# A change to a kernel

A Trainium2 kernel in Tile for eight cores. Each change is traced through the code before it is run; then its result is given, and at the end why.

## The inputs

From the reference program:

~~~python
kernel_name = 'mk_xattn_seq_d1_seqx_r8_48d724'
~~~

The reference program's inputs, by name, type and shape, before any split over the cores:

~~~text
x: bfloat16 [8, 256, 128]
ctx_768: bfloat16 [8, 1601, 96]
L0_xattn_wq1: bfloat16 [128, 1024]
L0_xattn_wk1: bfloat16 [128, 1024]
L0_xattn_wv1: bfloat16 [128, 1024]
L0_xattn_wo1: bfloat16 [1024, 128]
L0_xattn_bo1: bfloat16 [128]
L0_xattn_g1: bfloat16 [128]
L0_xattn_b1: bfloat16 [128]
L0_xattn_wq2: bfloat16 [128, 1024]
L0_xattn_wk2: bfloat16 [96, 1024]
L0_xattn_wv2: bfloat16 [96, 1024]
L0_xattn_wo2: bfloat16 [1024, 128]
L0_xattn_bo2: bfloat16 [128]
L0_xattn_g2: bfloat16 [128]
L0_xattn_b2: bfloat16 [128]
L0_xattn_w_ff1: bfloat16 [128, 1024]
L0_xattn_b_ff1: bfloat16 [1024]
L0_xattn_w_ff2: bfloat16 [512, 128]
L0_xattn_b_ff2: bfloat16 [128]
L0_xattn_g3: bfloat16 [128]
L0_xattn_b3: bfloat16 [128]
~~~

## The kernel

This version passes the check below.

~~~python
from concourse import bass, mybir
BF = mybir.dt.bfloat16
F32 = mybir.dt.float32
I32 = mybir.dt.int32
ACTF = mybir.ActivationFunctionType
OP = mybir.AluOpType
AX = mybir.AxisListType
ET = mybir.EngineType
ALL = ("core_a", "core_b", "hbm")
def input_shard_spec():
    return {"x": (ALL, None, None), "ctx_768": (ALL, None, None)}
def kernel(tc, ins, outs):
    nc = tc.nc
    out = outs[0]
    W = {k[len("L0_xattn_"):]: v for k, v in ins.items() if k.startswith("L0_xattn_")}
    x_d = ins["x"][0, :, :]
    c_d = ins["ctx_768"][0, :, :]
    with (
        tc.sbuf_pool(name="const", bufs=1) as cp,
        tc.sbuf_pool(name="work", bufs=3) as wp,
    ):
        def ct(shape, dt, name):
            return cp.tile(shape, dt, name=name)
        x_sb = ct([128, 2, 128], BF, "x_sb")
        vt1 = ct([128, 128], BF, "vt1")
        vta = ct([128, 128], BF, "vta")
        vtb = ct([128, 128], BF, "vtb")
        ident = ct([128, 128], BF, "ident")
        zw = ct([128, 512], BF, "zw")
        wq1 = ct([128, 1024], BF, "wq1")
        wk1 = ct([128, 1024], BF, "wk1")
        wv1 = ct([128, 1024], BF, "wv1")
        wv2 = ct([96, 1024], BF, "wv2")
        wo1 = ct([128, 8, 128], BF, "wo1")
        wo2 = ct([128, 8, 128], BF, "wo2")
        wf1 = ct([128, 1024], BF, "wf1")
        wf2 = ct([128, 4, 128], BF, "wf2")
        cst = ct([128, 13, 96], BF, "cst")
        ones = ct([128, 1], F32, "ones")
        gd = ct([128, 64], F32, "gd")
        gd2 = ct([128, 64], F32, "gd2")
        cnt = ct([128, 1], F32, "cnt")
        cnti = ct([1, 1], I32, "cnti")
        neg_half = ct([128, 2], F32, "neg_half")
        vcol1 = ct([128, 2], F32, "vcol1")
        vcol2 = ct([128, 2], F32, "vcol2")
        vcol3 = ct([128, 2], F32, "vcol3")
        rall = ct([128, 2, 2, 16], F32, "rall")
        hT = ct([128, 256], BF, "hT")
        qT1 = ct([128, 2, 8, 128], BF, "qT1")
        kT1 = ct([128, 8, 256], BF, "kT1")
        v1 = ct([128, 2, 16, 65], BF, "v1")
        condT = ct([96, 13, 124], BF, "condT")
        wqT = ct([128, 8, 128], BF, "wqT")
        wkT = ct([128, 8, 96], BF, "wkT")
        A = ct([128, 16, 96], BF, "A")
        V2 = ct([128, 13, 16, 65], BF, "V2")
        x1 = ct([128, 2, 128], F32, "x1")
        x2 = ct([128, 2, 128], F32, "x2")
        h2T = ct([128, 2, 128], BF, "h2T")
        h3T = ct([128, 2, 128], BF, "h3T")
        QT = ct([96, 2, 16, 128], BF, "QT")
        oT = ct([128, 2, 8, 128], BF, "oT")
        y = ct([128, 2, 128], BF, "y")
        every = ct([128, 8, 256], BF, "every")
        on_s = [ct([128, 1024], BF, f"on_s{t}") for t in range(2)]
        on_x = [ct([128, 1024], BF, f"on_x{t}") for t in range(2)]
        ident32 = ct([128, 128], F32, "ident32")
        ge0 = ct([128, 512], F32, "ge0")
        ge1 = ct([128, 512], F32, "ge1")
        Av = A[:].rearrange("p (a b) c -> p a b c", b=2)
        nc.vector.memset(vt1[:], 0.0)
        nc.sync.dma_start(out=x_sb[:], in_=x_d.rearrange("(p t) d -> p t d", t=2))
        h0, h1 = slice(0, 512), slice(512, 1024)
        nc.sync.dma_start(out=wq1[:, h0], in_=W["wq1"][:, h0])
        nc.sync.dma_start(out=wk1[:, h0], in_=W["wk1"][:, h0])
        nc.sync.dma_start(out=vt1[0:1, :], in_=W["g1"][:].unsqueeze(0))
        nc.sync.dma_start(out=vt1[1:2, :], in_=W["b1"][:].unsqueeze(0))
        nc.sync.dma_start(out=wq1[:, h1], in_=W["wq1"][:, h1])
        nc.sync.dma_start(out=wk1[:, h1], in_=W["wk1"][:, h1])
        nc.sync.dma_start(out=wv1[:], in_=W["wv1"][:, :])
        nc.sync.dma_start(out=cst[0:123, :, :], in_=c_d[0:1599, :].rearrange("(p c) d -> p c d", c=13))
        nc.sync.dma_start(out=cst[123:124, 0:2, :], in_=c_d[1599:1601, :].unsqueeze(0))
        nc.sync.dma_start_transpose(out=wkT[:], in_=W["wk2"][:, :])
        nc.sync.dma_start_transpose(out=wqT[:], in_=W["wq2"][:, :])
        nc.sync.dma_start(out=wo1[:], in_=W["wo1"][:, :].rearrange("(c p) d -> p c d", p=128))
        nc.sync.dma_start(out=wv2[:], in_=W["wv2"][:, :])
        nc.sync.dma_start(out=wo2[:], in_=W["wo2"][:, :].rearrange("(c p) d -> p c d", p=128))
        nc.sync.dma_start(out=wf1[:], in_=W["w_ff1"][:, :])
        nc.sync.dma_start(out=wf2[:], in_=W["w_ff2"][:, :].rearrange("(c p) d -> p c d", p=128))
        nc.vector.memset(zw[:], 0.0)
        nc.vector.memset(vta[:], 0.0)
        nc.vector.memset(vtb[:], 0.0)
        nc.gpsimd.memset(neg_half[:], -0.5)
        nc.gpsimd.memset(ident[:], 0.0)
        nc.gpsimd.affine_select(out=ident[:], in_=ident[:], compare_op=OP.not_equal, fill=1.0,
                                base=0, pattern=[[-1, 128]], channel_multiplier=1)
        nc.gpsimd.memset(condT[:, 2:13, 123:124], 0.0)
        nc.gpsimd.memset(v1[:, :, :, 64:65], 1.0)
        nc.gpsimd.memset(ones[:], 1.0)
        def sel(rows, r):
            return ident[0:rows, r:r + 1].to_broadcast([rows, 128])
        P = {}
        def tile_of(tag, shape, dt, name):
            return P[tag].tile(list(shape), dt, name=name, tag=tag)
        def acc(name, shape=(128, 512), dt=F32):
            return tile_of("acc", shape, dt, name)
        def misc(name, shape=(128, 512), dt=F32):
            return tile_of("misc", shape, dt, name)
        def sct(name, shape=(128, 2, 512), dt=F32):
            return tile_of("sc", shape, dt, name)
        def sct_bf(name, shape=None, dt=None):
            return sct(name, (128, 2, 1024), BF)[:, 0, :]
        def ccopy(eng, o, i):
            if eng == "a":
                nc.scalar.copy(o, i)
            else:
                nc.vector.tensor_copy(o, i)
        def ln_stats(src, mv):
            st = wp.tile([128, 6], F32, name="bnst")
            nc.vector.bn_stats(out=st[:], in_=src)
            nc.vector.bn_aggr(out=mv, in_=st[:])
        def ln_rstd(var, rs, n):
            ve = wp.tile([128, 2], F32, name="ve")
            nc.vector.tensor_scalar(out=ve[:, 0:n], in0=var, scalar1=1e-5, scalar2=None, op0=OP.add)
            nc.gpsimd.tensor_tensor(out=rs, in0=ve[:, 0:n], in1=neg_half[:, 0:n], op=OP.pow)
        def ln_norm(src, mean, rs):
            nrm = wp.tile([128, 128], BF, name="nrm")
            nc.vector.tensor_scalar(out=nrm[:], in0=src, scalar1=mean, scalar2=rs, op0=OP.subtract, op1=OP.mult)
            return nrm
        def ln_T(nrm, vc, hT_out, ptile, eng="v"):
            pt = ptile("pt", (128, 128), BF)
            nc.tensor.transpose(pt[:], nrm[:], ident[:])
            if eng == "a":
                nc.scalar.activation(hT_out, pt[:], ACTF.Identity, bias=vc[:, 1:2], scale=vc[:, 0:1])
                return
            nc.vector.tensor_scalar(out=hT_out, in0=pt[:], scalar1=vc[:, 0:1], scalar2=vc[:, 1:2],
                                    op0=OP.mult, op1=OP.add)
        def ln_a(src):
            mv = wp.tile([128, 2], F32, name="mv")
            rs = wp.tile([128, 1], F32, name="rs")
            ln_stats(src, mv[:])
            ln_rstd(mv[:, 1:2], rs[:], 1)
            return src, mv, rs
        def ln_b(st, vc, hT_out, ptile):
            src, mv, rs = st
            nrm = ln_norm(src, mv[:, 0:1], rs[:])
            ln_T(nrm, vc, hT_out, ptile)
        def cond_T(c0, n, eng, ptile):
            pc = ptile("pc", (96, 1024), BF)
            for i in range(n):
                rows = 124 if c0 + i < 2 else 123
                nc.tensor.transpose(pc[:, i * 124:i * 124 + rows], cst[0:rows, c0 + i, :], ident[0:rows, 0:rows])
            pcv = pc[:, 0:n * 124].rearrange("p (a b) -> p a b", b=124)
            if c0 < 2:
                ccopy(eng, condT[:, c0:2, :], pcv[:, 0:2 - c0, :])
            c1 = max(c0, 2)
            ccopy(eng, condT[:, c1:c0 + n, 0:123], pcv[:, c1 - c0:n, 0:123])
        v2_done = set()
        deferred = []
        def v2_chunk(j, c, eng, ptile):
            pb = ptile("pv2")
            nc.tensor.matmul(pb[0:124, :], lhsT=condT[:, c, :], rhs=wv2[:, j * 512:(j + 1) * 512], start=True, stop=True)
            def evac():
                ccopy(eng, V2[0:124, c, 8 * j:8 * j + 8, 0:64], pb[0:124, :].rearrange("p (h d) -> p h d", d=64))
                v2_done.add((j, c))
            if eng == "a":
                deferred.append(evac)
            else:
                evac()
        def flush():
            while deferred:
                deferred.pop(0)()
        def a_build(p0, par, eng, ptile):
            pa = ptile("pa")
            for i in range(4):
                nc.tensor.matmul(pa[:, i * 96:(i + 1) * 96], lhsT=wqT[par * 64:(par + 1) * 64, p0 + i, :],
                                 rhs=wkT[par * 64:(par + 1) * 64, p0 + i, :], start=True, stop=True)
            ccopy(eng, Av[:, p0:p0 + 4, par, :], pa[:, 0:384].rearrange("p (a c) -> p a c", c=96))
        def k_proj(g, eng, ptile):
            pq = ptile("pk")
            for i in range(2):
                nc.tensor.matmul(pq[:, i * 256:(i + 1) * 256], lhsT=wk1[:, (2 * g + i) * 128:(2 * g + i + 1) * 128], rhs=hT[:], start=True, stop=True)
            ccopy(eng, kT1[:, 2 * g:2 * g + 2, :].rearrange("p a b -> p (a b)"), pq[:])
        def q_proj(t, j, eng, ptile):
            pq = ptile("pq")
            for i in range(4):
                nc.tensor.matmul(pq[:, i * 128:(i + 1) * 128], lhsT=wq1[:, (4 * j + i) * 128:(4 * j + i + 1) * 128],
                                 rhs=hT[:, t * 128:(t + 1) * 128], start=True, stop=True)
            ccopy(eng, qT1[:, t, 4 * j:4 * j + 4, :].rearrange("p a b -> p (a b)"), pq[:])
        def v1_proj(c, j, eng, ptile):
            pb = ptile("pv1")
            nc.tensor.matmul(pb[:], lhsT=hT[:, c * 128:(c + 1) * 128], rhs=wv1[:, j * 512:(j + 1) * 512], start=True, stop=True)
            ccopy(eng, v1[:, c, 8 * j:8 * j + 8, 0:64], pb[:].rearrange("p (h d) -> p h d", d=64))
        def self_scores(t, g, neg=None):
            return self_exp(self_mm(t, g, neg))
        def self_mm(t, g, neg=None):
            sc = sct("sc1")
            scv = sc[:].rearrange("p b (c a q) -> p b c a q", c=2, a=2)
            for c in range(2):
                for i in range(2):
                    p = 2 * g + i
                    for par in range(2):
                        sl = slice(par * 64, par * 64 + 64)
                        nc.tensor.matmul(scv[:, par, c, i, :], lhsT=kT1[sl, p, c * 128:(c + 1) * 128],
                                         rhs=qT1[sl, t, p, :], start=True, stop=neg is None)
                        if neg is not None:
                            h = 2 * p + par
                            nc.tensor.matmul(scv[:, par, c, i, :], lhsT=neg["sel"][:, h:h + 1].to_broadcast([128, 128]),
                                             rhs=neg["mT"][:], start=False, stop=True)
            return sc
        def self_exp(sc):
            e1 = wp.tile([128, 2, 2, 2, 128], BF, name="e1", bufs=8)
            nc.scalar.activation(e1[:].rearrange("p a b c d -> p (a b c d)"), sc[:].rearrange("p a b -> p (a b)"), ACTF.Exp, scale=0.125)
            return e1
        def norm_out(ac, rr, on, g):
            acv = ac[:, 0:260].rearrange("p (h d) -> p h d", d=65)
            nc.vector.reciprocal(rr, acv[:, :, 64])
            nc.vector.tensor_tensor(out=on[:, g * 256:(g + 1) * 256].rearrange("p (h d) -> p h d", d=64), in0=acv[:, :, 0:64],
                                    in1=rr.unsqueeze(2).to_broadcast([128, 4, 64]), op=OP.mult)
        def self_pv(t, g, e1, on, ptile):
            ac = ptile("ac1")
            first = True
            for c in range(2):
                for i in range(2):
                    for par in range(2):
                        hh = 2 * i + par
                        nc.tensor.matmul(ac[:, hh * 65:(hh + 1) * 65], lhsT=e1[:, par, c, i, :], rhs=v1[:, c, 4 * g + hh, :],
                                         start=first, stop=(c == 1), skip_group_check=True)
                        first = False
            norm_out(ac, rall[:, 0, t, 4 * g:4 * g + 4], on, g)
        def o_T(on, t, i0, n, eng, ptile):
            po = ptile("po", (128, 1024), BF)
            for i in range(n):
                nc.tensor.transpose(po[:, i * 128:(i + 1) * 128], on[:, (i0 + i) * 128:(i0 + i + 1) * 128], ident[:])
            ccopy(eng, oT[:, t, i0:i0 + n, :].rearrange("p a b -> p (a b)"), po[:, 0:n * 128])
        def o_proj(ps, wo, t, i0, n, brow=None, xres=None):
            if brow is not None:
                nc.tensor.matmul(ps, lhsT=sel(*brow[1:]), rhs=brow[0][:], start=True, stop=False)
            if xres is not None:
                nc.tensor.matmul(ps, lhsT=ident[:], rhs=xres, start=False, stop=False)
            for i in range(i0, i0 + n):
                nc.tensor.matmul(ps, lhsT=oT[:, t, i, :], rhs=wo[:, i, :], start=False, stop=(i == 7))
        def q2_proj(t, g, eng, ptile):
            pq = ptile("pq2")
            for i in range(4):
                nc.tensor.matmul(pq[0:96, i * 128:(i + 1) * 128], lhsT=A[:, 4 * g + i, :], rhs=h2T[:, t, :], start=True, stop=True)
            ccopy(eng, QT[:, t, 4 * g:4 * g + 4, :].rearrange("p a b -> p (a b)"), pq[0:96, :])
        def dummies(sc, n):
            for _ in range(n):
                nc.tensor.matmul(sc[:, 1, :], lhsT=zw[:, 0:128], rhs=zw[:], start=True, stop=True)
        def x_scores(items, neg=None, sc=None):
            if sc is None:
                sc = sct("sc2")
            for i, (t, g, c) in enumerate(items):
                nc.tensor.matmul(sc[0:124, i, :], lhsT=condT[:, c, :], rhs=QT[:, t, 4 * g:4 * g + 4, :],
                                 start=True, stop=neg is None, skip_group_check=neg is not None)
                if neg is not None:
                    for hh in range(4):
                        h = 4 * g + hh
                        nc.tensor.matmul(sc[0:124, i, hh * 128:(hh + 1) * 128], lhsT=neg["sel"][:, h:h + 1].to_broadcast([128, 124]),
                                         rhs=neg["mT"][:], start=False, stop=True, skip_group_check=True)
            return sc
        def x_exp(sc, items):
            n = len(items)
            e2 = wp.tile([128, 2, 4, 128], BF, name="e2", bufs=16)
            nc.scalar.activation(e2[0:124, 0:n].rearrange("p a b c -> p (a b c)"), sc[0:124, 0:n, :].rearrange("p a b -> p (a b)"), ACTF.Exp, scale=0.125)
            return e2
        acs = {}
        def x_pv(e2, i, item, on):
            t, g, c = item
            if c == 0:
                acs[t, g] = acc("ac2")
            ac = acs[t, g]
            kk = 124 if c < 2 else 123
            for hh in range(4):
                nc.tensor.matmul(ac[:, hh * 65:(hh + 1) * 65], lhsT=e2[0:kk, i, hh, :], rhs=V2[0:kk, c, 4 * g + hh, :],
                                 start=(c == 0 and hh == 0), stop=(c == 12), skip_group_check=True)
            if c == 12:
                norm_out(ac, rall[:, 1, t, 4 * g:4 * g + 4], on, g)
        def ff1_bias(k, ps):
            for i in range(4):
                nc.tensor.matmul(ps[:, i * 128:(i + 1) * 128], lhsT=vtb[:], rhs=sel(128, 2 + 4 * k + i),
                                 start=(i == 0), stop=False, skip_group_check=True)
        def ff1_main(t, k, ps):
            for i in range(4):
                f = 4 * k + i
                nc.tensor.matmul(ps[:, i * 128:(i + 1) * 128], lhsT=wf1[:, f * 128:(f + 1) * 128], rhs=h3T[:, t, :],
                                 start=False, stop=True, skip_group_check=True)
        def ff2(t, a_src, ge, po):
            u = wp.tile([128, 4, 128], BF, name="u")
            nc.tensor.matmul(po, lhsT=sel(128, 11), rhs=vtb[:], start=True, stop=False)
            for hf in range(2):
                fs = slice(256 * hf, 256 * hf + 256)
                nc.vector.tensor_tensor(out=u[:, 2 * hf:2 * hf + 2, :].rearrange("p a b -> p (a b)"), in0=a_src[:, fs], in1=ge[:, fs], op=OP.mult)
                for i in range(2 * hf, 2 * hf + 2):
                    nc.tensor.matmul(po, lhsT=u[:, i, :], rhs=wf2[:, i, :], start=False, stop=(i == 3), skip_group_check=True)
            nc.vector.tensor_tensor(out=y[:, t, :], in0=po, in1=x2[:, t, :], op=OP.add)
        with (
            tc.manual_schedule(engines={ET.PE, ET.Activation, ET.DVE, ET.Pool}),
            tc.psum_pool(name="sc", bufs=2) as P["sc"],
            tc.psum_pool(name="acc", bufs=2) as P["acc"],
            tc.psum_pool(name="misc", bufs=2) as P["misc"],
        ):
            wt = sct("warm")
            for i in range(8):
                nc.tensor.matmul(wt[:, 0, :], lhsT=zw[:, 0:128], rhs=zw[:], start=True, stop=True)
            nc.vector.tensor_copy(ident32[:], ident[:])
            mv1 = ct([128, 2, 2], F32, "mv1")
            rs1 = ct([128, 2], F32, "rs1")
            for t in range(2):
                ln_stats(x_sb[:, t, :], mv1[:, t, :])
                ln_rstd(mv1[:, t, 1:2], rs1[:, t:t + 1], 1)
            nrm1 = [ln_norm(x_sb[:, t, :], mv1[:, t, 0:1], rs1[:, t:t + 1]) for t in range(2)]
            nc.gpsimd.memset(V2[:, :, :, 64:65], 1.0)
            for r, n in enumerate(["bo1", "g2", "b2"]):
                nc.gpsimd.dma_start(out=vta[r:r + 1, :], in_=W[n][:].unsqueeze(0))
            nc.gpsimd.dma_start(out=vtb[2:10, :], in_=W["b_ff1"][:].rearrange("(a b) -> a b", b=128))
            for r, n in ((0, "g3"), (1, "b3"), (10, "bo2"), (11, "b_ff2")):
                nc.gpsimd.dma_start(out=vtb[r:r + 1, :], in_=W[n][:].unsqueeze(0))
            def keep(n):
                for _ in range(n):
                    nc.tensor.matmul(wt[:, 0, 0:256], lhsT=zw[:, 0:128], rhs=zw[:, 0:256], start=True, stop=True)
            pv = misc("pv", (128, 128), BF)
            nc.tensor.transpose(pv[:], vt1[:], ident[:])
            nc.vector.tensor_copy(vcol1[:], pv[:, 0:2])
            ln_T(nrm1[0], vcol1, hT[:, 0:128], misc)
            keep(1)
            ln_T(nrm1[1], vcol1, hT[:, 128:256], misc, "a")
            keep(1)
            v2q = [(j, c) for j in range(2) for c in range(13)]
            def v2(eng, ptile=misc, n=1):
                for _ in range(n):
                    if v2q:
                        v2_chunk(*v2q.pop(0), eng, ptile)
            e = {}
            def q_pairs(t, p0, n, eng, ptile):
                pq = ptile("pq")
                for i in range(n):
                    nc.tensor.matmul(pq[:, i * 128:(i + 1) * 128], lhsT=wq1[:, (p0 + i) * 128:(p0 + i + 1) * 128],
                                     rhs=hT[:, t * 128:(t + 1) * 128], start=True, stop=True)
                ccopy(eng, qT1[:, t, p0:p0 + n, :].rearrange("p a b -> p (a b)"), pq[:, 0:n * 128])
            def k_pair(p, eng, ptile):
                pk = ptile("pk")
                nc.tensor.matmul(pk[:, 0:256], lhsT=wk1[:, p * 128:(p + 1) * 128], rhs=hT[:], start=True, stop=True)
                ccopy(eng, kT1[:, p, :], pk[:, 0:256])
            q_pairs(0, 0, 2, "a", acc)
            k_pair(0, "v", misc)
            k_pair(1, "a", acc)
            q_pairs(0, 2, 2, "a", misc)
            k_proj(1, "v", acc)
            k_proj(2, "v", acc)
            q_proj(0, 1, "a", misc)
            e[0, 0] = self_scores(0, 0)
            k_proj(3, "v", misc)
            v1_proj(0, 0, "v", misc)
            e[0, 1] = self_scores(0, 1)
            v1_proj(1, 0, "v", acc)
            v1_proj(0, 1, "v", misc)
            e[0, 2] = self_scores(0, 2)
            v1_proj(1, 1, "v", acc)
            e[0, 3] = self_scores(0, 3)
            def self_pv_mm(t, g, ac):
                first = True
                for c in range(2):
                    for i in range(2):
                        for par in range(2):
                            hh = 2 * i + par
                            nc.tensor.matmul(ac[:, hh * 65:(hh + 1) * 65], lhsT=e[t, g][:, par, c, i, :], rhs=v1[:, c, 4 * g + hh, :],
                                             start=first, stop=(c == 1), skip_group_check=True)
                            first = False
                acv = ac[:, 0:260].rearrange("p (h d) -> p h d", d=65)
                rr = rall[:, 0, t, 4 * g:4 * g + 4]
                return acv, rr, g
            def rec(b):
                nc.vector.reciprocal(b[1], b[0][:, :, 64])
            def scale(b, on):
                acv, rr, g = b
                nc.vector.tensor_tensor(out=on[:, g * 256:(g + 1) * 256].rearrange("p (h d) -> p h d", d=64), in0=acv[:, :, 0:64],
                                        in1=rr.unsqueeze(2).to_broadcast([128, 4, 64]), op=OP.mult)
            def sc_one(name, shape=None, dt=None):
                return sct(name)[:, 0, :]
            b = [self_pv_mm(0, 0, misc("ac1_0"))]
            q_proj(1, 0, "a", sc_one)
            b += [self_pv_mm(0, 1, acc("ac1_1"))]
            rec(b[0])
            rec(b[1])
            scale(b[0], on_s[0])
            scale(b[1], on_s[0])
            b += [self_pv_mm(0, 2, misc("ac1_2"))]
            rec(b[2])
            q_proj(1, 1, "a", sc_one)
            b += [self_pv_mm(0, 3, acc("ac1_3"))]
            scale(b[2], on_s[0])
            rec(b[3])
            scale(b[3], on_s[0])
            o_T(on_s[0], 0, 0, 4, "a", misc)
            ps1 = acc("ps1")
            nc.tensor.matmul(ps1[:, 0:128], lhsT=sel(128, 0), rhs=vta[:], start=True, stop=False)
            nc.tensor.matmul(ps1[:, 0:128], lhsT=ident[:], rhs=x_sb[:, 0, :], start=False, stop=False)
            sc0 = self_mm(1, 0)
            o_T(on_s[0], 0, 4, 2, "a", misc)
            o_T(on_s[0], 0, 6, 2, "v", misc)
            o_proj(ps1[:, 0:128], wo1, 0, 0, 6)
            o_proj(ps1[:, 0:128], wo1, 0, 6, 2)
            st = ln_a(ps1[:, 0:128])
            e[1, 0] = self_exp(sc0)
            a_build(0, 0, "a", misc)
            a_build(0, 1, "a", acc)
            e[1, 1] = self_scores(1, 1)
            cond_T(0, 4, "v", misc)
            pvc = acc("pvc", (128, 128), BF)
            nc.tensor.transpose(pvc[:], vta[:], ident[:])
            src, mv, rs = st
            nrm = ln_norm(src, mv[:, 0:1], rs[:])
            nc.vector.tensor_copy(vcol2[:], pvc[:, 1:3])
            e[1, 2] = self_scores(1, 2)
            ln_T(nrm, vcol2, h2T[:, 0, :], misc)
            sc3 = self_mm(1, 3)
            pqs = [misc("pq2"), acc("pq2")]
            for i in range(4):
                nc.tensor.matmul(pqs[i // 2][0:96, (i % 2) * 128:(i % 2 + 1) * 128], lhsT=A[:, i, :], rhs=h2T[:, 0, :], start=True, stop=True)
            for i, eng in ((1, "a"), (0, "v")):
                ccopy(eng, QT[:, 0, 2 * i:2 * i + 2, :].rearrange("p a b -> p (a b)"), pqs[i][0:96, 0:256])
            e[1, 3] = self_exp(sc3)
            nc.vector.tensor_copy(x1[:, 0, :], ps1[:, 0:128])
            cond_T(4, 4, "v", misc)
            b = self_pv_mm(1, 0, acc("ac1"))
            rec(b)
            scale(b, on_s[1])
            v2("v", acc)
            order = [(0, 0), (0, 1), (1, 0), (1, 1), (0, 2), (0, 3), (1, 2), (1, 3)]
            items = [(t, g, c) for t, g in order for c in range(13)]
            steps = [items[0:1]] + [items[i:i + 2] for i in range(1, 103, 2)] + [items[103:104]]
            seq = [("x", it) for it in steps]
            def produce(n):
                if n < len(seq):
                    kind, a = seq[n]
                    scs[n] = x_scores(a) if kind == "x" else self_mm(1, a)
            scs = {}
            produce(0)
            produce(1)
            cond_T(8, 5, "v", misc)
            self_pv(1, 1, e[1, 1], on_s[1], acc)
            v2("v", misc)
            def a_oproj(t, wo, brow, xres, fin):
                ps = misc("psp")
                o_proj(ps[:, 0:128], wo, t, 0, 8, brow, xres)
                fin(ps[:, 0:128])
            def fin1(ps):
                nc.vector.tensor_copy(x1[:, 1, :], ps)
            def fin2(ps):
                nc.vector.tensor_tensor(out=x2[:, 0, :], in0=ps, in1=x1[:, 0, :], op=OP.add)
            lnst = {}
            def lna(key, src):
                lnst[key] = ln_a(src)
            def lnn(key):
                src, mv, rs = lnst[key]
                lnst[key] = ln_norm(src, mv[:, 0:1], rs[:])
            def lnt(key, vc, o):
                ln_T(lnst[key], vc, o, misc)
            def both(*fs):
                for f in fs:
                    f()
            def vc3():
                pc3 = misc("pc3", (128, 128), BF)
                nc.tensor.transpose(pc3[:], vtb[:], ident[:])
                nc.vector.tensor_copy(vcol3[:], pc3[:, 0:2])
            def L(f, *a):
                return lambda: f(*a)
            closed = {}
            def b_pv(g):
                self_pv(1, g, e[1, g], on_s[1], acc)
            def after(t, g):
                return lambda s: closed.get((t, g), 99) < s
            def a_build2():
                pas = [misc("pa"), misc("pa")]
                for par in range(2):
                    for i in range(4):
                        nc.tensor.matmul(pas[par][:, i * 96:(i + 1) * 96], lhsT=wqT[par * 64:(par + 1) * 64, 4 + i, :],
                                         rhs=wkT[par * 64:(par + 1) * 64, 4 + i, :], start=True, stop=True)
                for par in range(2):
                    nc.vector.tensor_copy(Av[:, 4:8, par, :], pas[par][:, 0:384].rearrange("p (a c) -> p a c", c=96))
            chains = [
                [(st, None, L(v2, "v")) for st in (0, 1, 2, 4, 6, 7, 9, 10, 11, 12, 14)] + [(16 + (7 * c) // 4, None, L(v2, "v")) for c in range(13)],
                [(0, None, L(q2_proj, 0, 1, "v", misc)), (15, None, L(a_build2)),
                 (19, None, L(q2_proj, 0, 2, "v", misc)), (27, None, L(q2_proj, 0, 3, "v", misc)),
                 (35, None, L(q2_proj, 1, 2, "v", misc)), (41, None, L(q2_proj, 1, 3, "v", misc))],
                [(g - 1, None, L(b_pv, g)) for g in range(2, 4)] + [
                    (3, None, L(o_T, on_s[1], 1, 0, 8, "v", misc)),
                    (4, None, L(both, L(a_oproj, 1, wo1, (vta, 128, 0), x_sb[:, 1, :], fin1), L(lna, "b2", x1[:, 1, :]))),
                    (5, None, L(lnn, "b2")),
                    (7, None, L(lnt, "b2", vcol2, h2T[:, 1, :])),
                    (8, None, L(q2_proj, 1, 0, "v", misc)),
                    (13, None, L(q2_proj, 1, 1, "v", misc))],
                [(27, after(0, 3), L(o_T, on_x[0], 0, 0, 8, "v", misc)),
                 (29, None, L(a_oproj, 0, wo2, (vtb, 128, 10), None, fin2)),
                 (30, None, L(lna, "a3", x2[:, 0, :])),
                 (30, None, L(vc3)),
                 (31, None, L(lnn, "a3")),
                 (33, None, L(lnt, "a3", vcol3, h3T[:, 0, :]))],
                [(20 + g, after(1, g), L(o_T, on_x[1], 1, 2 * g, 2, "v", misc)) for g in range(3)],
            ]
            pend = []
            tail = {}
            nst = len(steps)
            v2_old = set(v2_done)
            s = 0
            for n, (kind, a) in enumerate(seq):
                if kind == "s":
                    e[1, a] = self_exp(scs.pop(n))
                    produce(n + 2)
                    continue
                e2 = x_exp(scs.pop(n), a)
                flush()
                produce(n + 2)
                for i, it in enumerate(a):
                    pend.append((e2, i, it))
                if s == 30:
                    coll = tc.collective(replica_groups=[list(range(8))], shared_outs=[every[:]], sems=4)
                    tail["cc"] = coll.__enter__()
                if s == nst - 4:
                    po = tail["po"] = acc("po2")
                    o_proj(po[:, 0:128], wo2, 1, 0, 6, (vtb, 128, 10))
                    nc.tensor.matmul(po[:, 0:128], lhsT=ident32[:], rhs=x1[:, 1, :], start=False, stop=False)
                m = 0
                while pend and m < 4 and (pend[0][2][1] // 2, pend[0][2][2]) in v2_old:
                    b = pend.pop(0)
                    x_pv(*b, on_x[b[2][0]])
                    if b[2][2] == 12:
                        closed[b[2][0], b[2][1]] = s
                    m += 1
                v2_old = set(v2_done)
                for ch in chains:
                    if ch and ch[0][0] <= s and (ch[0][1] is None or ch[0][1](s)):
                        ch.pop(0)[2]()
                s += 1
            assert not pend and not v2q and not any(chains)
            def bias2(ps, f0):
                for i in range(2):
                    nc.tensor.matmul(ps[:, i * 128:(i + 1) * 128], lhsT=vtb[:], rhs=sel(128, 2 + f0 + i),
                                     start=(i == 0), stop=False, skip_group_check=True)
            def main2(t, ps, f0):
                for i in range(2):
                    nc.tensor.matmul(ps[:, i * 128:(i + 1) * 128], lhsT=wf1[:, (f0 + i) * 128:(f0 + i + 1) * 128],
                                     rhs=h3T[:, t, :], start=False, stop=True, skip_group_check=True)
            def warm(ps, n, w=256):
                for _ in range(n):
                    nc.tensor.matmul(ps[:, 256:256 + w], lhsT=zw[:, 0:128], rhs=zw[:, 0:w], start=False, stop=True, skip_group_check=True)
            po = tail["po"]
            ga = sct("ga")
            aa = sct("aa")
            ff1_bias(1, ga[:, 0, :])
            ff1_main(0, 1, ga[:, 0, :])
            ff1_bias(0, aa[:, 0, :])
            nc.scalar.activation(ge0[:], ga[:, 0, :], ACTF.Gelu)
            o_T(on_x[1], 1, 6, 2, "v", misc)
            ff1_main(0, 0, aa[:, 0, :])
            o_proj(po[:, 0:128], wo2, 1, 6, 2)
            st = src, mv, rs = ln_a(po[:, 0:128])
            cen = wp.tile([128, 128], BF, name="nrm")
            nc.vector.tensor_scalar(out=cen[:], in0=src, scalar1=mv[:, 0:1], scalar2=None, op0=OP.subtract)
            rf = rall[:].rearrange("p a b c -> p (a b c)")
            nc.vector.tensor_scalar(out=gd[:], in0=rf, scalar1=1e-25, scalar2=None, op0=OP.is_gt)
            nc.vector.scalar_tensor_tensor(out=gd2[:], in0=rf, scalar=1e25, in1=gd[:], op0=OP.is_lt, op1=OP.mult, accum_out=cnt[:])
            nc.scalar.copy(x2[:, 1, :], po[:, 0:128])
            gb0 = acc("gb0")
            gb1 = misc("gb1")
            bias2(gb0, 4)
            bias2(gb1, 6)
            ab = sct("ab")
            ff1_bias(0, ab[:, 0, :])
            warm(gb0, 6)
            nc.tensor.matmul(ab[0:1, 1, 0:1], lhsT=cnt[:], rhs=ones[:], start=True, stop=True)
            dg = wp.tile([128, 128], BF, name="dg")
            nc.vector.tensor_scalar(out=dg[:], in0=ident[:], scalar1=rs[:], scalar2=None, op0=OP.mult)
            pt = misc("ptd")
            nc.tensor.matmul(pt[:, 0:128], lhsT=cen[:], rhs=dg[:], start=True, stop=True)
            u0 = wp.tile([128, 4, 128], BF, name="u")
            u0f = u0[:].rearrange("p a b -> p (a b)")
            nc.vector.tensor_tensor(out=u0f[:, 0:256], in0=aa[:, 0, 0:256], in1=ge0[:, 0:256], op=OP.mult)
            nc.vector.tensor_scalar(out=h3T[:, 1, :], in0=pt[:, 0:128], scalar1=vcol3[:, 0:1], scalar2=vcol3[:, 1:2],
                                    op0=OP.mult, op1=OP.add)
            nc.vector.tensor_tensor(out=u0f[:, 256:512], in0=aa[:, 0, 256:512], in1=ge0[:, 256:512], op=OP.mult)
            nc.vector.tensor_scalar(out=cnti[:], in0=ab[0:1, 1, 0:1], scalar1=8192.0, scalar2=0.5, op0=OP.is_equal, op1=OP.is_lt)
            warm(gb0, 3)
            main2(1, gb0, 4)
            main2(1, gb1, 6)
            nc.scalar.activation(ge1[:, 0:256], gb0[:, 0:256], ACTF.Gelu)
            nc.scalar.activation(ge1[:, 256:512], gb1[:, 0:256], ACTF.Gelu)
            ff1_main(1, 0, ab[:, 0, :])
            pf = [misc("pff0")[:, 0:128], sct("pff1")[:, 0, 0:128]]
            for t in range(2):
                nc.tensor.matmul(pf[t], lhsT=sel(128, 11), rhs=vtb[:], start=True, stop=False, skip_group_check=True)
            for i in range(4):
                nc.tensor.matmul(pf[0], lhsT=u0[:, i, :], rhs=wf2[:, i, :], start=False, stop=(i == 3), skip_group_check=True)
            u1 = wp.tile([128, 4, 128], BF, name="u")
            for hf in range(2):
                fs = slice(256 * hf, 256 * hf + 256)
                nc.vector.tensor_tensor(out=u1[:, 2 * hf:2 * hf + 2, :].rearrange("p a b -> p (a b)"), in0=ab[:, 0, fs], in1=ge1[:, fs], op=OP.mult)
                for i in range(2 * hf, 2 * hf + 2):
                    nc.tensor.matmul(pf[1], lhsT=u1[:, i, :], rhs=wf2[:, i, :], start=False, stop=(i == 3), skip_group_check=True)
            nc.vector.tensor_tensor(out=y[:, 0, :], in0=pf[0], in1=x2[:, 0, :], op=OP.add)
            nc.vector.tensor_tensor(out=y[:, 1, :], in0=pf[1], in1=x2[:, 1, :], op=OP.add)
        nbad = nc.values_load(cnti[0:1, 0:1], min_val=0, max_val=1)
        with tc.For_i(0, nbad, 1):
            with (
                tc.psum_pool(name="fsc", bufs=2) as P["sc"],
                tc.psum_pool(name="facc", bufs=2) as P["acc"],
                tc.psum_pool(name="fmisc", bufs=2) as P["misc"],
            ):
                selt = ct([128, 16], BF, "selt")
                nc.vector.tensor_tensor(out=selt[:], in0=ident[:, 0:16], in1=ident[:, 16:32], op=OP.add)
                mx = ct([128, 16], F32, "mx")
                nm = ct([128, 16], F32, "nm")
                lo = ct([128, 16], F32, "lo")
                hl = ct([128, 128], BF, "hl")
                mT = ct([128, 128], BF, "mT")
                m4 = ct([128, 4], F32, "m4")
                neg = {"sel": selt, "mT": mT}
                def spread_max():
                    nc.vector.tensor_scalar(out=nm[:], in0=mx[:], scalar1=-1.0, scalar2=None, op0=OP.mult)
                    nc.vector.memset(hl[:], 0.0)
                    nc.vector.tensor_copy(hl[:, 0:16], nm[:])
                    nc.vector.tensor_tensor(out=lo[:], in0=nm[:], in1=hl[:, 0:16], op=OP.subtract)
                    nc.vector.tensor_copy(hl[:, 16:32], lo[:])
                    pm = misc("pm", (128, 128), BF)
                    nc.tensor.transpose(pm[:], hl[:], ident[:])
                    nc.vector.tensor_copy(mT[:], pm[:])
                for t in range(2):
                    for p in range(8):
                        sc = sct("fsc1")
                        for par in range(2):
                            sl = slice(par * 64, par * 64 + 64)
                            nc.tensor.matmul(sc[:, par, 0:256], lhsT=qT1[sl, t, p, :], rhs=kT1[sl, p, :], start=True, stop=True)
                        nc.vector.reduce_max(out=mx[:, 2 * p:2 * p + 2], in_=sc[:, :, 0:256], axis=AX.X)
                    spread_max()
                    for g in range(4):
                        self_pv(t, g, self_scores(t, g, neg), on_s[t], acc)
                    o_T(on_s[t], t, 0, 8, "v", misc)
                    ps = acc("fps1")
                    o_proj(ps[:, 0:128], wo1, t, 0, 8, (vta, 128, 0), x_sb[:, t, :])
                    nc.vector.tensor_copy(x1[:, t, :], ps[:, 0:128])
                    ln_b(ln_a(x1[:, t, :]), vcol2, h2T[:, t, :], misc)
                    for g in range(4):
                        q2_proj(t, g, "v", misc)
                    for h in range(16):
                        for c, n, w in ((0, 2, 124), (2, 4, 123), (6, 4, 123), (10, 3, 123)):
                            pm4 = misc("pm4")
                            nc.tensor.matmul(pm4[:, 0:n * w], lhsT=QT[:, t, h, :], rhs=condT[:, c:c + n, 0:w], start=True, stop=True)
                            nc.vector.reduce_max(out=m4[:, (c + 2) // 4:(c + 2) // 4 + 1], in_=pm4[:, 0:n * w], axis=AX.X)
                        nc.vector.reduce_max(out=mx[:, h:h + 1], in_=m4[:], axis=AX.X)
                    spread_max()
                    for g in range(4):
                        for c in range(13):
                            x_pv(x_exp(x_scores([(t, g, c)], neg), [(t, g, c)]), 0, (t, g, c), on_x[t])
                    o_T(on_x[t], t, 0, 8, "v", misc)
                    ps = acc("fps2")
                    o_proj(ps[:, 0:128], wo2, t, 0, 8, (vtb, 128, 10))
                    nc.vector.tensor_tensor(out=x2[:, t, :], in0=ps[:, 0:128], in1=x1[:, t, :], op=OP.add)
                    ln_b(ln_a(x2[:, t, :]), vcol3, h3T[:, t, :], misc)
                    fg = sct("ffg")
                    for k in range(2):
                        ff1_bias(k, fg[:, k, :])
                        ff1_main(t, k, fg[:, k, :])
                    nc.scalar.activation(ge0[:], fg[:, 1, :], ACTF.Gelu)
                    uf = wp.tile([128, 4, 128], BF, name="u")
                    nc.vector.tensor_tensor(out=uf[:].rearrange("p a b -> p (a b)"), in0=fg[:, 0, :], in1=ge0[:], op=OP.mult)
                    pff = acc("fpff")
                    nc.tensor.matmul(pff[:, 0:128], lhsT=sel(128, 11), rhs=vtb[:], start=True, stop=False)
                    for i in range(4):
                        nc.tensor.matmul(pff[:, 0:128], lhsT=uf[:, i, :], rhs=wf2[:, i, :], start=False, stop=(i == 3))
                    nc.vector.tensor_tensor(out=y[:, t, :], in0=pff[:, 0:128], in1=x2[:, t, :], op=OP.add)
        yf = y[:].rearrange("p a b -> p (a b)")
        out_v = out[:, :, :].rearrange("r (p t) d -> p r (t d)", t=2)
        parts = [slice(32 * i, 32 * i + 32) for i in range(4)]
        for ps, sem in zip(parts, tail["cc"].sems):
            tail["cc"].remote_dma_broadcast_einops(every[ps], yf[ps], remote_sem=sem, repeat="R p f -> S p R f")
        for i, (ps, sem) in enumerate(zip(parts, tail["cc"].sems)):
            tail["cc"].wait_inc(sem, 16, acquire=[every[ps]])
            (nc.scalar if i % 2 else nc.sync).dma_start(out=out_v[ps], in_=every[ps])
        coll.__exit__(None, None, None)
~~~

## The check

Each version is built for the chip and then run in the instruction-level simulator with its race detector on. The run must end, and the outputs must be finite and agree with the reference within bounds. A version can fail by a data race, a semaphore race, a deadlock, NaN or inf, wrong values, a read of memory that it has not written, or a refusal by the build. The simulator fills memory that was never written with NaN and refuses most reads of bytes that still belong to an earlier tile. Tile gives a tile its slot at its first write; tiles of one tag take their slots in the order in which the code first writes them, while other ready work may be reordered; a deadlock over slots is found when the kernel is built. The race detector takes semaphore waits and drains, with what follows from them, as order. Queue order serves between TensorE's matmuls and transposes, except in the row-tile case below; on another engine it does not order a compute instruction's write after an earlier compute instruction's read, whatever the distance. It also counts as data races, when nothing orders them, two engines on one PSUM bank and 32-partition quadrant, reads included; two matmuls from different row tiles of one tiling mode into one bank and quadrant; and two Pool instructions in which different Q7 cores both read or both write the same 16 partitions, the cores being counted from each operand's start partition. A wait on an engine's compute instruction covers its earlier compute instructions. Most reads of SBUF or PSUM bytes last written under another tensor's name are refused, padding included.

## Change 1, to the kernel above

~~~diff
--- before.py
+++ after.py
@@ -68,7 +68,6 @@
         ident32 = ct([128, 128], F32, "ident32")
         ge0 = ct([128, 512], F32, "ge0")
         ge1 = ct([128, 512], F32, "ge1")
-        Av = A[:].rearrange("p (a b) c -> p a b c", b=2)
         nc.vector.memset(vt1[:], 0.0)
         nc.sync.dma_start(out=x_sb[:], in_=x_d.rearrange("(p t) d -> p t d", t=2))
         h0, h1 = slice(0, 512), slice(512, 1024)
@@ -171,12 +170,16 @@
         def flush():
             while deferred:
                 deferred.pop(0)()
-        def a_build(p0, par, eng, ptile):
-            pa = ptile("pa")
-            for i in range(4):
-                nc.tensor.matmul(pa[:, i * 96:(i + 1) * 96], lhsT=wqT[par * 64:(par + 1) * 64, p0 + i, :],
-                                 rhs=wkT[par * 64:(par + 1) * 64, p0 + i, :], start=True, stop=True)
-            ccopy(eng, Av[:, p0:p0 + 4, par, :], pa[:, 0:384].rearrange("p (a c) -> p a c", c=96))
+        def a_build(gs, eng, ptiles):
+            pas = [pt("pa") for pt in ptiles]
+            for g, pa in zip(gs, pas):
+                for i in range(2):
+                    for par in range(2):
+                        h = 2 * i + par
+                        nc.tensor.matmul(pa[:, h * 96:(h + 1) * 96], lhsT=wqT[par * 64:(par + 1) * 64, 2 * g + i, :],
+                                         rhs=wkT[par * 64:(par + 1) * 64, 2 * g + i, :], start=True, stop=True)
+            for g, pa in zip(gs, pas):
+                ccopy(eng, A[:, 4 * g:4 * g + 4, :].rearrange("p a c -> p (a c)"), pa[:, 0:384])
         def k_proj(g, eng, ptile):
             pq = ptile("pk")
             for i in range(2):
@@ -303,7 +306,7 @@
             tc.psum_pool(name="misc", bufs=2) as P["misc"],
         ):
             wt = sct("warm")
-            for i in range(8):
+            for i in range(7):
                 nc.tensor.matmul(wt[:, 0, :], lhsT=zw[:, 0:128], rhs=zw[:], start=True, stop=True)
             nc.vector.tensor_copy(ident32[:], ident[:])
             mv1 = ct([128, 2, 2], F32, "mv1")
@@ -321,6 +324,7 @@
             def keep(n):
                 for _ in range(n):
                     nc.tensor.matmul(wt[:, 0, 0:256], lhsT=zw[:, 0:128], rhs=zw[:, 0:256], start=True, stop=True)
+            keep(1)
             pv = misc("pv", (128, 128), BF)
             nc.tensor.transpose(pv[:], vt1[:], ident[:])
             nc.vector.tensor_copy(vcol1[:], pv[:, 0:2])
@@ -381,8 +385,8 @@
             def sc_one(name, shape=None, dt=None):
                 return sct(name)[:, 0, :]
             b = [self_pv_mm(0, 0, misc("ac1_0"))]
+            b += [self_pv_mm(0, 1, acc("ac1_1"))]
             q_proj(1, 0, "a", sc_one)
-            b += [self_pv_mm(0, 1, acc("ac1_1"))]
             rec(b[0])
             rec(b[1])
             scale(b[0], on_s[0])
@@ -405,8 +409,7 @@
             o_proj(ps1[:, 0:128], wo1, 0, 6, 2)
             st = ln_a(ps1[:, 0:128])
             e[1, 0] = self_exp(sc0)
-            a_build(0, 0, "a", misc)
-            a_build(0, 1, "a", acc)
+            a_build((0,), "a", (misc,))
             e[1, 1] = self_scores(1, 1)
             cond_T(0, 4, "v", misc)
             pvc = acc("pvc", (128, 128), BF)
@@ -425,10 +428,6 @@
             e[1, 3] = self_exp(sc3)
             nc.vector.tensor_copy(x1[:, 0, :], ps1[:, 0:128])
             cond_T(4, 4, "v", misc)
-            b = self_pv_mm(1, 0, acc("ac1"))
-            rec(b)
-            scale(b, on_s[1])
-            v2("v", acc)
             order = [(0, 0), (0, 1), (1, 0), (1, 1), (0, 2), (0, 3), (1, 2), (1, 3)]
             items = [(t, g, c) for t, g in order for c in range(13)]
             steps = [items[0:1]] + [items[i:i + 2] for i in range(1, 103, 2)] + [items[103:104]]
@@ -439,6 +438,10 @@
                     scs[n] = x_scores(a) if kind == "x" else self_mm(1, a)
             scs = {}
             produce(0)
+            b = self_pv_mm(1, 0, acc("ac1"))
+            rec(b)
+            scale(b, on_s[1])
+            v2("v", acc)
             produce(1)
             cond_T(8, 5, "v", misc)
             self_pv(1, 1, e[1, 1], on_s[1], acc)
@@ -473,17 +476,9 @@
                 self_pv(1, g, e[1, g], on_s[1], acc)
             def after(t, g):
                 return lambda s: closed.get((t, g), 99) < s
-            def a_build2():
-                pas = [misc("pa"), misc("pa")]
-                for par in range(2):
-                    for i in range(4):
-                        nc.tensor.matmul(pas[par][:, i * 96:(i + 1) * 96], lhsT=wqT[par * 64:(par + 1) * 64, 4 + i, :],
-                                         rhs=wkT[par * 64:(par + 1) * 64, 4 + i, :], start=True, stop=True)
-                for par in range(2):
-                    nc.vector.tensor_copy(Av[:, 4:8, par, :], pas[par][:, 0:384].rearrange("p (a c) -> p a c", c=96))
             chains = [
                 [(st, None, L(v2, "v")) for st in (0, 1, 2, 4, 6, 7, 9, 10, 11, 12, 14)] + [(16 + (7 * c) // 4, None, L(v2, "v")) for c in range(13)],
-                [(0, None, L(q2_proj, 0, 1, "v", misc)), (15, None, L(a_build2)),
+                [(0, None, L(a_build, (1,), "v", (misc,))), (2, None, L(q2_proj, 0, 1, "v", misc)), (15, None, L(a_build, (2, 3), "v", (misc, misc))),
                  (19, None, L(q2_proj, 0, 2, "v", misc)), (27, None, L(q2_proj, 0, 3, "v", misc)),
                  (35, None, L(q2_proj, 1, 2, "v", misc)), (41, None, L(q2_proj, 1, 3, "v", misc))],
                 [(g - 1, None, L(b_pv, g)) for g in range(2, 4)] + [
~~~

### Trace

1. The hunks in order.
 - `Av` (the pair view of `A`) is deleted.
 - `a_build(p0, par, eng, ptile)` becomes `a_build(gs, eng, ptiles)`. There is one `pa` tile per head group `g`, holding four 96-column blocks at `h = 2 * i + par`, and one contiguous copy goes into `A[:, 4g:4g+4, :]`.
 - Warm matmuls on `wt` go from 8 to 7, and a `keep(1)` on `wt` is added before `pv`.
 - `ac1_1` (tag acc) is issued before `q_proj(1, 0, "a", sc_one)` (tag sc).
 - Two early `a_build` calls (misc, acc) become one, `a_build((0,), "a", (misc,))`.
 - The `ac1` block for (1,0) and one `v2("v", acc)` move from before `produce(0)` to after it.
 - `a_build2` is deleted. The second chain gains `a_build (1,)` at 0 and `(2, 3)` at 15, and `q2_proj(0,1)` moves from 0 to 2.

2. Deleted view. `Av` was used only by the old `a_build` and by `a_build2`, both replaced. No use of the name remains. Closed.

3. New `a_build`, indices. For `gs=(0,)`:
 - i=0, par=0: h=0, columns 0:96, operands `wqT[0:64, 0, :]` and `wkT[0:64, 0, :]`.
 - i=0, par=1: h=1, columns 96:192, operands `wqT[64:128, 0, :]` and `wkT[64:128, 0, :]`.
 - i=1 gives h=2 and h=3 from pair 1, columns 192:384.
 Head 4g+h equals 2·(2g+i)+par, which is the old `Av[:, p, par]` location. For g=3, i=1, par=1 the pair is 7 and the head 15. The output is 384 fp32, or 1536 bytes, inside one 2 KiB bank. The copy flattens `A[:, 4g:4g+4, :]` to 384 contiguous columns. Values and shapes agree with before.

4. Does each matmul's `start=True` harm its neighbours? It clears has_written bits over the bank, but no later matmul accumulates onto these columns, and data is kept. The values close by that.

5. Which row tiles write the bank? The operands start at partition 0 when par=0 and at partition 64 when par=1, with K=64. The stationary operand has 128 columns, so each output covers all 128 partitions, that is all four quadrants. The row tile follows the operands' start partition, so the pair comprises two row tiles, rows 0-63 and rows 64-127, of the same 64-row mode.
 Before, `par` was fixed over a whole `pa` tile: `a_build(0, 0, "a", misc)` and `a_build(0, 1, "a", acc)` put the two halves in different tiles. `a_build2` likewise had `pas[par]`. Now `pa[:, h * 96:(h + 1) * 96]` with `h = 2 * i + par` puts both halves into the same bank.

6. Is anything ordering the par=0 write before the par=1 write? They are neighbours on the TensorE queue: `for i in range(2): for par in range(2):` with nothing between. Both read `wqT` and `wkT`, loaded earlier by one DMA each, so the second matmul has no new producer to wait for. The copy `ccopy(eng, A[...], pa[:, 0:384])` comes only after all four.
 The order therefore rests on queue order alone. The Trainium skill's PSUM page states that different row tiles may not access one bank at the same time and that software must synchronise them; it measured a collision error from two such writes into one bank and quadrant. Tile's dependency tracker leaves two TensorE instructions with queue order only, which suffices except across row tiles.
 Do disjoint columns help? The conflict is by bank and quadrant, not by address, so 0:96 against 96:192 still conflicts. Four columns or more already raised the error in the measurements, and here there are 96.

7. Could a different layout of the passing code contradict this reading? `self_mm` alternates `par` too, but writes `scv[:, par, c, i, :]`. The view of `[128, 2, 512]` fp32 gives each `par` its own 2 KiB, hence its own bank. In the fallback, `sc[:, par, 0:256]` also splits by bank. With `neg`, the extra matmuls use 128 rows, which is another tiling mode. Two 64-row tiles in one bank appear in the printed code only in the changed `a_build`. The suspicion stands: a data race on the first call, and again for g=1, 2 and 3.

8. Does a slot deadlock at build come earlier? The acc order is now `ac1_3`, `ps1`, `pvc`, `pq2`, `ac1`, the `v2` tile. `ps1` is held until the copy into `x1[:, 0, :]`. `pvc` takes the slot left by `ac1_3`, whose readers, `rec(b[3])` and `scale(b[3], ...)`, are earlier on DVE. `pq2` takes the slot left by `pvc`, freed by the `vcol2` copy, which precedes the `h2T` write it needs. `ac1` takes whichever is released after the `QT` copies or the `x1` copy, both earlier. No cycle.
 Misc: the first `pa` needs one of the two `o_T` slots, whose copies are already issued. The pair at step 15 takes two slots of two; their copies follow both matmul groups and depend on nothing later, and earlier misc users (`q2`, `v2`) evacuate at once on DVE with "v".

9. Tag sc with the moves. `produce(0)` takes one sc tile after the `sc3` tile; its inputs are condT chunk 0 from `cond_T(0, 4, ...)` and `QT[:, 0, 0:4]`, both written earlier. The moved `ac1` block uses acc and `e[1, 0]`, written earlier. The moved `v2` writes `(0, 0)` in `v2_done` still before `v2_old = set(v2_done)`. `ac1_1` before `q_proj(1, 0, ...)` needs only `e[0, 1]` and `v1`, both evacuated before. Closed.

10. Chain timing for `A` and `QT`. Group 0 of `A` is written before the `pq2` matmuls that read `A[:, i, :]` for i 0..3. `a_build (1,)` fires at s=0 and `q2_proj(0, 1)` at s=2. The first reader of `QT[:, 0, 4:8]` is item 13, (0,1,0), in step 7, produced at n=5. `q2_proj(1, 1)` at 13 reads heads 4-7, ready. Groups 2 and 3 at 15 precede `q2_proj(0, 2)` at 19. No unwritten read.

11. Warm-up. `keep(1)` writes `wt[:, 0, 0:256]` from `zw`, 128 rows, in a tile already first written and used again later by the same helper. No new reader. Closed.

12. Weighing. Indices, values, slot order and timing all hold. The fault is in `a_build`: 64-row matmuls from rows 0 and 64 write all quadrants of one bank back to back, ordered only by the TensorE queue, which does not serve across row tiles. It needs no particular schedule and is met at the first call, before step 0 of the cross-attention loop. The expected result is a data race reported on PSUM.

Verdict before the run: it fails with a data race (chance of passing: 3 in 100).

### Result

The version failed with a data race.

~~~text
concourse.bass_interp.WorkerRaceCondition: Worker process crashed during simulation: 1 (exit code 1), 2 (exit code 1), 3 (exit code 1), 4 (exit code 1), 5 (exit code 1), 6 (exit code 1), 7 (exit code 1), 8 (exit code 1)
Worker 1 raised bass_rust.PsumBankConflict: PSUM bank conflict (core 0): PE WRITE(pa_425) and the earlier PE WRITE(pa_425) both use PSUM bank 6, partitions 0-31, and nothing orders them: the earlier instruction is PE instruction #264 and engine PE is only synchronized with PE instructions through #246. PSUM collision: two Tensor Engine matmuls from different row tiles (stationary operands at SBUF partitions 0 and 64, tiling mode 64x128) write the same PSUM bank quadrant (partitions 0-127 and 0-127) without ordering. The PE array runs different row tiles of one tiling mode concurrently; on trn2 [cut]
Prior Instruction I-426 :  PE Matmult wait:S[DMAHW2_88]>=32 out=[dt.float32@pa_425_set:[[512, 128], [1, 96]]] in=[dt.bfloat16@wkT_131_set:[[768, 64], [1, 96]], dt.bfloat16@wqT_130_set:[[1024, 64], [1, 128]]] start_tensor_calc=True stop_tensor_calc=True tile_size=(64, 128) tile_position=(0, 0) ldweights=False  layer=timed_kernel
Current Instruction I-427 :  PE Matmult out=[dt.float32@pa_425_set+96:[[512, 128], [1, 96]]] in=[dt.bfloat16@wkT_131_set+49152:[[768, 64], [1, 96]], dt.bfloat16@wqT_130_set+65536:[[1024, 64], [1, 128]]] start_tensor_calc=True stop_tensor_calc=True tile_size=(64, 128) tile_position=(64, 0) ldweights=False  layer=timed_kernel
Prior Instruction Traceback:
File "kernel.py", line 412, in kernel
a_build((0,), "a", (misc,))
File "kernel.py", line 179, in a_build
nc.tensor.matmul(pa[:, h * 96:(h + 1) * 96], lhsT=wqT[par * 64:(par + 1) * 64, 2 * g + i, :],
~~~

## Trying a fix

Steps 5 and 6 found it: I-426 and I-427 are the par=0 and par=1 matmuls of `a_build((0,), ...)`, stationary at partitions 0 and 64, both in `pa_425`, bank 6. A repair needs one bank per `par` for every group; the (1,) and (2, 3) calls share the slip.

~~~diff
--- before.py
+++ after.py
@@ -173,12 +173,12 @@
         def a_build(gs, eng, ptiles):
             pas = [pt("pa") for pt in ptiles]
-            for g, pa in zip(gs, pas):
-                for i in range(2):
-                    for par in range(2):
-                        h = 2 * i + par
-                        nc.tensor.matmul(pa[:, h * 96:(h + 1) * 96], lhsT=wqT[par * 64:(par + 1) * 64, 2 * g + i, :],
-                                         rhs=wkT[par * 64:(par + 1) * 64, 2 * g + i, :], start=True, stop=True)
-            for g, pa in zip(gs, pas):
-                ccopy(eng, A[:, 4 * g:4 * g + 4, :].rearrange("p a c -> p (a c)"), pa[:, 0:384])
+            p0, n = 2 * gs[0], 2 * len(gs)
+            for par, pa in enumerate(pas):
+                for i in range(n):
+                    nc.tensor.matmul(pa[:, i * 96:(i + 1) * 96], lhsT=wqT[par * 64:(par + 1) * 64, p0 + i, :],
+                                     rhs=wkT[par * 64:(par + 1) * 64, p0 + i, :], start=True, stop=True)
+            Av = A[:].rearrange("p (a b) c -> p a b c", b=2)
+            for par, pa in enumerate(pas):
+                ccopy(eng, Av[:, p0:p0 + n, par, :], pa[:, 0:n * 96].rearrange("p (a c) -> p a c", c=96))
         def k_proj(g, eng, ptile):
             pq = ptile("pk")
@@ -410,5 +410,5 @@
             st = ln_a(ps1[:, 0:128])
             e[1, 0] = self_exp(sc0)
-            a_build((0,), "a", (misc,))
+            a_build((0,), "a", (misc, acc))
             e[1, 1] = self_scores(1, 1)
             cond_T(0, 4, "v", misc)
@@ -479,5 +479,5 @@
             chains = [
                 [(st, None, L(v2, "v")) for st in (0, 1, 2, 4, 6, 7, 9, 10, 11, 12, 14)] + [(16 + (7 * c) // 4, None, L(v2, "v")) for c in range(13)],
-                [(0, None, L(a_build, (1,), "v", (misc,))), (2, None, L(q2_proj, 0, 1, "v", misc)), (15, None, L(a_build, (2, 3), "v", (misc, misc))),
+                [(0, None, L(a_build, (1,), "v", (misc, misc))), (2, None, L(q2_proj, 0, 1, "v", misc)), (15, None, L(a_build, (2, 3), "v", (misc, misc))),
                  (19, None, L(q2_proj, 0, 2, "v", misc)), (27, None, L(q2_proj, 0, 3, "v", misc)),
                  (35, None, L(q2_proj, 1, 2, "v", misc)), (41, None, L(q2_proj, 1, 3, "v", misc))],
~~~

Each `pa` bank now receives matmuls from one row tile only, and its next user waits for the copy. Group 1 stays deferred to step 0 and groups 2 and 3 to step 15. The extra tiles are the new risk: acc regains the passing order `ps1`, `pa`, `pvc`, and the misc pair at step 0 follows users that DVE empties earlier. A fault hidden behind the moved blocks is possible, but steps 8 to 11 found none. Chance of passing: 92 in 100.

The patched version passed the check.

The pass confirms that one bank per `par` cures the fault: nothing orders the two row tiles against each other, but they now write separate banks; the patched version was not run on a chip. The try's "A repair needs one bank per `par`" is too strict: a synchronisation between the two row tiles' matmuls in one bank would also answer the rule. It gives up the one contiguous copy per group and takes a second tile for groups 0 and 1, while the deferral to steps 0 and 15 stays. The `(1,)` and `(2, 3)` repairs were not tested apart. The code shows no other place to mend.

## Why change 1 failed

The deciding rule is in the message and on the Trainium skill's PSUM page: different row tiles of one tiling mode may not use one bank and quadrant unsynchronised. Before the change, `par` was fixed within each `pa`, so each bank saw one row tile between synchronised points. The fault is real on a chip: that page measured error 1004 from such writes at four or more fp32 columns per matmul, and these have 96.

The trace in hindsight. Steps 5 and 6 decided it, and the race was met at the first call, as step 12 expected.

Step 6 is right in "the second matmul has no new producer to wait for": the second matmul is printed without a wait. Step 7 is right in "Two 64-row tiles in one bank appear in the printed code only in the changed `a_build`": no other place is found.

The patched version keeps the moved `produce(0)` block, `keep(1)`, the `ac1_1` order and the chain steps 0, 2, 15 and 19, so its pass supports steps 9, 10 and 11. It takes an extra acc tile for group 0 and an extra misc tile for group 1, so its pass does not test step 8 as written. The failing version itself does: a deadlock over slots is found at the build, and that version was built and stopped only in the simulation.

To carry over. When matmuls with 64-row operands are regrouped into fewer PSUM tiles, check that each bank and 32-partition quadrant receives matmuls from only one operand start partition between synchronised points, since disjoint columns and queue order do not separate row tiles.
